# TensorE issue order in the mixer: the per-block state-space steps, the next item's row transposes and the FFN work beside them

A Trainium2 kernel in raw Bass, reviewed for correctness before it was run.

## The reference

~~~python
import numpy as np
import jax
import jax.numpy as jnp
def _softmax(x, axis=-1):
    return jax.nn.softmax(x, axis=axis)
def _gelu(x):
    return jax.nn.gelu(x, approximate=True)
def _silu(x):
    return jax.nn.silu(x)
def _sigmoid(x):
    return jax.nn.sigmoid(x)
def _layernorm(x, axis=-1, eps=1e-05):
    m = jnp.mean(x, axis=axis, keepdims=True)
    v = jnp.var(x, axis=axis, keepdims=True)
    return (x - m) / jnp.sqrt(v + eps)
def _scatter_add(tgt, idx, src, axis=0):
    return tgt.at[idx].add(src)
def _segment_sum(src, seg, n):
    return jax.ops.segment_sum(src, seg, n)
kernel_name = 'mk_macaron_d1_jaxref_r4_623bad'
def setup_inputs(seed: int=0):
    np.random.seed(seed)
    _w = jnp.asarray
    def _L0_attn_setup():
        import jax, jax.numpy as jnp
        import numpy as np
        from jax import lax
        HIDDEN = 512
        INTER = 1024
        NHEADS = 64
        HEADDIM = INTER // NHEADS
        STATE = 128
        NGROUPS = 1
        CONVK = 4
        CHUNK = 64
        CONV_DIM = INTER + 2 * NGROUPS * STATE
        EPS = 1e-05
        DT_MIN, DT_MAX = (0.0, 100.0)
        def _segsum(x):
            l = x.shape[-1]
            xx = jnp.broadcast_to(x[..., None], x.shape + (l,))
            m1 = jnp.tril(jnp.ones((l, l), bool), -1)
            s = jnp.cumsum(jnp.where(m1, xx, 0.0), axis=-2)
            m2 = jnp.tril(jnp.ones((l, l), bool), 0)
            return jnp.where(m2, s, -jnp.inf)
        key = jax.random.key(seed)
        ks = jax.random.split(key, 4)
        B, S = (1, 1024)
        std = 0.02
        return {'hidden_states': jax.random.normal(ks[0], (B, S, HIDDEN), jnp.float32), 'in_proj_w': jax.random.normal(ks[1], (INTER + CONV_DIM + NHEADS, HIDDEN), jnp.float32) * std, 'conv_w': jax.random.normal(ks[2], (CONV_DIM, 1, CONVK), jnp.float32) * std, 'conv_b': jnp.zeros((CONV_DIM,), jnp.float32), 'dt_bias': jnp.ones((NHEADS,), jnp.float32), 'A_log': jnp.log(jnp.arange(1, NHEADS + 1, dtype=jnp.float32)), 'D': jnp.ones((NHEADS,), jnp.float32), 'norm_w': jnp.ones((INTER,), jnp.float32), 'out_proj_w': jax.random.normal(ks[3], (HIDDEN, INTER), jnp.float32) * std}
    _L0_attn_in = _L0_attn_setup()
    def _L0_ffn_setup():
        import jax, jax.numpy as jnp
        import numpy as np
        HIDDEN = 512
        INTER = 2048
        SCALE = 64.0
        def fwht(x):
            orig_shape = x.shape
            n = orig_shape[-1]
            x = x.reshape(-1, n)
            h = 1
            while h < n:
                x = x.reshape(-1, n // (2 * h), 2, h)
                a, b = (x[:, :, 0, :], x[:, :, 1, :])
                x = jnp.stack([a + b, a - b], axis=2).reshape(-1, n)
                h *= 2
            return (x / jnp.sqrt(jnp.asarray(n, x.dtype))).reshape(orig_shape)
        key = jax.random.key(seed)
        ks = jax.random.split(key, 8)
        inp = jax.random.normal(ks[0], (4, 512, HIDDEN), dtype=jnp.float32)
        SU_ug = jnp.where(jax.random.bernoulli(ks[1], 0.5, (HIDDEN,)), 1.0, -1.0).astype(jnp.float32)
        SU_dp = jnp.where(jax.random.bernoulli(ks[2], 0.5, (INTER,)), 1.0, -1.0).astype(jnp.float32)
        Wscale_ug = jax.random.uniform(ks[3], (2 * INTER,), jnp.float32, 0.5, 1.5)
        Wscale_dp = jax.random.uniform(ks[4], (HIDDEN,), jnp.float32, 0.5, 1.5)
        W_up = jax.random.normal(ks[5], (INTER, HIDDEN), dtype=jnp.float32) * 0.02
        W_gate = jax.random.normal(ks[6], (INTER, HIDDEN), dtype=jnp.float32) * 0.02
        W_down = jax.random.normal(ks[7], (HIDDEN, INTER), dtype=jnp.float32) * 0.02
        return {'input': inp, 'SU_ug': SU_ug, 'SU_dp': SU_dp, 'Wscale_ug': Wscale_ug, 'Wscale_dp': Wscale_dp, 'W_up': W_up, 'W_gate': W_gate, 'W_down': W_down}
    _L0_ffn_in = _L0_ffn_setup()
    _d = {'L0_attn_hidden_states': _L0_attn_in['hidden_states'], 'L0_attn_in_proj_w': _L0_attn_in['in_proj_w'], 'L0_attn_conv_w': _L0_attn_in['conv_w'], 'L0_attn_conv_b': _L0_attn_in['conv_b'], 'L0_attn_dt_bias': _L0_attn_in['dt_bias'], 'L0_attn_A_log': _L0_attn_in['A_log'], 'L0_attn_D': _L0_attn_in['D'], 'L0_attn_norm_w': _L0_attn_in['norm_w'], 'L0_attn_out_proj_w': _L0_attn_in['out_proj_w'], 'L0_ffn_SU_ug': _L0_ffn_in['SU_ug'], 'L0_ffn_SU_dp': _L0_ffn_in['SU_dp'], 'L0_ffn_Wscale_ug': _L0_ffn_in['Wscale_ug'], 'L0_ffn_Wscale_dp': _L0_ffn_in['Wscale_dp'], 'L0_ffn_W_up': _L0_ffn_in['W_up'], 'L0_ffn_W_gate': _L0_ffn_in['W_gate'], 'L0_ffn_W_down': _L0_ffn_in['W_down']}
    _x0 = _d['L0_attn_hidden_states']
    _d['L0_attn_hidden_states'] = jax.random.normal(jax.random.fold_in(jax.random.key(seed), 1), (4, 512, 512), dtype=_x0.dtype)
    del _x0
    return _d
def reference(L0_attn_hidden_states, L0_attn_in_proj_w, L0_attn_conv_w, L0_attn_conv_b, L0_attn_dt_bias, L0_attn_A_log, L0_attn_D, L0_attn_norm_w, L0_attn_out_proj_w, L0_ffn_SU_ug, L0_ffn_SU_dp, L0_ffn_Wscale_ug, L0_ffn_Wscale_dp, L0_ffn_W_up, L0_ffn_W_gate, L0_ffn_W_down):
    def _L0_attn_ref(hidden_states, in_proj_w, conv_w, conv_b, dt_bias, A_log, D, norm_w, out_proj_w):
        import jax, jax.numpy as jnp
        import numpy as np
        from jax import lax
        HIDDEN = 512
        INTER = 1024
        NHEADS = 64
        HEADDIM = INTER // NHEADS
        STATE = 128
        NGROUPS = 1
        CONVK = 4
        CHUNK = 64
        CONV_DIM = INTER + 2 * NGROUPS * STATE
        EPS = 1e-05
        DT_MIN, DT_MAX = (0.0, 100.0)
        def _segsum(x):
            l = x.shape[-1]
            xx = jnp.broadcast_to(x[..., None], x.shape + (l,))
            m1 = jnp.tril(jnp.ones((l, l), bool), -1)
            s = jnp.cumsum(jnp.where(m1, xx, 0.0), axis=-2)
            m2 = jnp.tril(jnp.ones((l, l), bool), 0)
            return jnp.where(m2, s, -jnp.inf)
        Bsz, S, _ = hidden_states.shape
        proj = hidden_states @ in_proj_w.T
        gate, xBC, dt = jnp.split(proj, [INTER, INTER + CONV_DIM], axis=-1)
        xBC_t = xBC.transpose(0, 2, 1)
        xBC_t = lax.conv_general_dilated(xBC_t, conv_w, (1,), [(CONVK - 1, 0)], dimension_numbers=('NCH', 'OIH', 'NCH'), feature_group_count=CONV_DIM)
        xBC = jax.nn.silu((xBC_t + conv_b[None, :, None]).transpose(0, 2, 1))
        x, Bmat, Cmat = jnp.split(xBC, [INTER, INTER + NGROUPS * STATE], axis=-1)
        A = -jnp.exp(A_log.astype(jnp.float32))
        dt = jnp.clip(jax.nn.softplus(dt + dt_bias), DT_MIN, DT_MAX)
        x = x.reshape(Bsz, S, NHEADS, HEADDIM).astype(jnp.float32)
        Bmat = jnp.tile(Bmat.reshape(Bsz, S, NGROUPS, STATE).astype(jnp.float32), (1, 1, NHEADS // NGROUPS, 1))
        Cmat = jnp.tile(Cmat.reshape(Bsz, S, NGROUPS, STATE).astype(jnp.float32), (1, 1, NHEADS // NGROUPS, 1))
        pad = (CHUNK - S % CHUNK) % CHUNK
        D_res = D[..., None] * jnp.pad(x, ((0, 0), (0, pad), (0, 0), (0, 0)))
        x = x * dt[..., None]
        Adt = A * dt
        def chunk(t):
            t = jnp.pad(t, ((0, 0), (0, pad)) + ((0, 0),) * (t.ndim - 2))
            return t.reshape(t.shape[0], -1, CHUNK, *t.shape[2:])
        x_c, A_c, B_c, C_c = (chunk(x), chunk(Adt), chunk(Bmat), chunk(Cmat))
        A_c = A_c.transpose(0, 3, 1, 2)
        A_cum = jnp.cumsum(A_c, axis=-1)
        L = jnp.exp(_segsum(A_c))
        G = jnp.einsum('bclhn,bcshn->bclsh', C_c, B_c)
        M = G * L.transpose(0, 2, 3, 4, 1)
        Y_diag = jnp.einsum('bclsh,bcshp->bclhp', M, x_c)
        decay_states = jnp.exp(A_cum[..., -1:] - A_cum)
        B_decay = B_c * decay_states.transpose(0, 2, 3, 1)[..., None]
        states = jnp.einsum('bclhn,bclhp->bchpn', B_decay, x_c)
        states = jnp.concatenate([jnp.zeros_like(states[:, :1]), states], axis=1)
        decay_chunk = jnp.exp(_segsum(jnp.pad(A_cum[..., -1], ((0, 0), (0, 0), (1, 0)))))
        new_states = jnp.einsum('bhzj,bjhpn->bzhpn', decay_chunk, states)
        states = new_states[:, :-1]
        state_decay_out = jnp.exp(A_cum).transpose(0, 2, 3, 1)
        Y_off = jnp.einsum('bclhn,bchpn->bclhp', C_c, states) * state_decay_out[..., None]
        y = (Y_diag + Y_off).reshape(Bsz, -1, NHEADS, HEADDIM) + D_res
        y = y[:, :S].reshape(Bsz, S, INTER)
        y = y * jax.nn.silu(gate)
        var = jnp.mean(jnp.square(y), axis=-1, keepdims=True)
        y = y * lax.rsqrt(var + EPS) * norm_w
        return y @ out_proj_w.T
    def _L0_ffn_ref(input, SU_ug, SU_dp, Wscale_ug, Wscale_dp, W_up, W_gate, W_down):
        import jax, jax.numpy as jnp
        import numpy as np
        HIDDEN = 512
        INTER = 2048
        SCALE = 64.0
        def fwht(x):
            orig_shape = x.shape
            n = orig_shape[-1]
            x = x.reshape(-1, n)
            h = 1
            while h < n:
                x = x.reshape(-1, n // (2 * h), 2, h)
                a, b = (x[:, :, 0, :], x[:, :, 1, :])
                x = jnp.stack([a + b, a - b], axis=2).reshape(-1, n)
                h *= 2
            return (x / jnp.sqrt(jnp.asarray(n, x.dtype))).reshape(orig_shape)
        n = SU_ug.shape[0]
        x = input.reshape(-1, n)
        x = fwht(x * SU_ug) / SCALE
        x_up = x @ W_up.T * (Wscale_ug[:INTER] * SCALE)
        x_gate = x @ W_gate.T * (Wscale_ug[INTER:] * SCALE)
        x = jax.nn.silu(x_gate) * x_up
        x = fwht(x * SU_dp) / SCALE
        x = x @ W_down.T * (Wscale_dp * SCALE)
        return x.reshape(input.shape)
    x = L0_attn_hidden_states
    x = x + 0.5 * _L0_ffn_ref(_layernorm(x, axis=-1), L0_ffn_SU_ug, L0_ffn_SU_dp, L0_ffn_Wscale_ug, L0_ffn_Wscale_dp, L0_ffn_W_up, L0_ffn_W_gate, L0_ffn_W_down)
    x = x + _L0_attn_ref(_layernorm(x, axis=-1), L0_attn_in_proj_w, L0_attn_conv_w, L0_attn_conv_b, L0_attn_dt_bias, L0_attn_A_log, L0_attn_D, L0_attn_norm_w, L0_attn_out_proj_w)
    x = x + 0.5 * _L0_ffn_ref(_layernorm(x, axis=-1), L0_ffn_SU_ug, L0_ffn_SU_dp, L0_ffn_Wscale_ug, L0_ffn_Wscale_dp, L0_ffn_W_up, L0_ffn_W_gate, L0_ffn_W_down)
    return x
_drawn_inputs = setup_inputs
def setup_inputs(seed=0):
    import zlib
    import numpy as np
    out = dict(_drawn_inputs(seed))
    spreads = {'L0_attn_conv_b': (0.0, 0.1),
     'L0_attn_dt_bias': (1.0, 0.2),
     'L0_attn_D': (1.0, 0.2),
     'L0_attn_norm_w': (1.0, 0.2)}
    factors = {}
    for name, (base, spread) in spreads.items():
        noise = np.random.default_rng([zlib.crc32(name.encode()), seed]).standard_normal(out[name].shape)
        drawn = base * np.exp(spread * noise) if base else spread * noise
        out[name] = jnp.asarray(drawn.astype(out[name].dtype))
    for name, factor in factors.items():
        out[name] = (out[name] * factor).astype(out[name].dtype)
    return out
~~~

## The kernel before

This version passed the check below.

Parts that the change does not touch are left out, as marked.

~~~python
from contextlib import ExitStack
import math
import numpy as np
import concourse.bass as bass
from concourse import mybir
F32 = mybir.dt.float32
F32R = mybir.dt.float32r
ALU = mybir.AluOpType
ACT = mybir.ActivationFunctionType
P = 128
BATCH, SEQ, HID = 4, 512, 512
TOK = BATCH * SEQ
NT = TOK // P
KH = HID // P
FF = 2048
CH = 256
NC = FF // CH
FB = FF // P
TPG = 512 // P
INTER, STATE, HEADS, HDIM = 1024, 128, 64, 16
NB = INTER // P
HPB = P // HDIM
NIN = 2 * NB + 3
BI_B, BI_C, BI_DT = 2 * NB, 2 * NB + 1, 2 * NB + 2
NCK = SEQ // P
EPS = 1e-5
C_H, C_I4, C_I2, C_END = 0, P, 2 * P, 2 * P + HEADS
_c = np.cumsum([0, KH, FB, 1, 1, NB, 40, 10, NB, HID]).tolist()
P_SUG, P_SUD, P_ALOG, P_DTB, P_D, P_CW, P_CB, P_NW, P_WDP, P_END = _c
PASSES = ((0, 0), (0, 1), (1, 0))
# ... lines 31 to 48 left out
def program(nc, x, wug, wsc, wdn, win, wout, cst, par, out):
    ug_s = nc.dram_tensor("ug_split", [NC, P, 2 * KH * 2 * CH], F32, kind="Internal").ap()
    dn_s = nc.dram_tensor("dn_split", [NC, P, 2 * 2 * HID], F32, kind="Internal").ap()
    in_s = nc.dram_tensor("in_split", [NIN + 1, P, 2 * HID], F32, kind="Internal").ap()
    out_s = nc.dram_tensor("out_split", [NB, P, 2 * HID], F32, kind="Internal").ap()
    mid_s = nc.dram_tensor("down_half", [FB, P, HID], F32, kind="Internal").ap()
    cum_m = nc.dram_tensor("cum_move", [NB, 2 * HPB, SEQ], F32, kind="Internal").ap()
    cum_s = nc.dram_tensor("cum_stay", [2, SEQ // 64, HEADS, 64], F32, kind="Internal").ap()
    with ExitStack() as ctx:
        res = ctx.enter_context(nc.sbuf_tensor("res", [P, NT, HID], F32))
        cs = ctx.enter_context(nc.sbuf_tensor("cs", [P, C_END], F32))
        pr = ctx.enter_context(nc.sbuf_tensor("pr", [P, P_WDP], F32))
        sug = ctx.enter_context(nc.sbuf_tensor("sug", [P, KH], F32))
        sud = ctx.enter_context(nc.sbuf_tensor("sud", [P, FB], F32))
        acol = ctx.enter_context(nc.sbuf_tensor("acol", [P, 1], F32))
        i2r = ctx.enter_context(nc.sbuf_tensor("i2r", [P, HEADS], F32R))
        ones = ctx.enter_context(nc.sbuf_tensor("ones", [P, P], F32))
        xn = ctx.enter_context(nc.sbuf_tensor("xn", [P, TPG, HID], F32))
        with nc.sbuf_tensor("raw", [P, 2, KH, 2 * CH], F32) as raw:
            pass
        fxT = ctx.enter_context(nc.sbuf_tensor("fxT", [P, 2, KH, SEQ], F32R))
        with nc.sbuf_tensor("draw", [P, 2, 2, HID], F32) as draw:
            pass
        wi = [ctx.enter_context(nc.sbuf_tensor(f"wi{i}", [P, 2, KH, P], F32R)) for i in range(2)]
        with nc.sbuf_tensor("last", [P, 2, HID], F32) as last:
            pass
        with nc.sbuf_tensor("parts", [P, 3, 2, HID], F32R) as parts:
            pass
        wj = [ctx.enter_context(nc.sbuf_tensor(f"wj{i}", [P, 2, KH, P], F32R)) for i in range(3)]
        xT = ctx.enter_context(nc.sbuf_tensor("xT", [P, 2, KH, SEQ], F32R))
        sc = ctx.enter_context(nc.sbuf_tensor("sc", [P, NC, 4], F32))
        gate = ctx.enter_context(nc.semaphore("gate"))
        projected = ctx.enter_context(nc.semaphore("projected"))
        wi_full = [ctx.enter_context(nc.semaphore(f"wi_full{i}")) for i in range(2)]
        wj_full = [ctx.enter_context(nc.semaphore(f"wj_full{i}")) for i in range(3)]
        banks = [ctx.enter_context(nc.psum_tensor(f"bank{i}", [P, 512], F32)) for i in range(8)]
# ... lines 85 to 121 left out
def begin(nc, s, x, wug, wsc, wdn, win, wout, cst, par, ug_s, dn_s, in_s, out_s, mid_s):
# ... lines 123 to 125 left out
    UNITS = 2 * NC
    PQ = P // FB
# ... lines 128 to 143 left out
    with ExitStack() as ctx:
        def sb(name, shape, dt=F32):
            return ctx.enter_context(nc.sbuf_tensor(f"b_{name}", shape, dt))
        def sem(name):
            return ctx.enter_context(nc.semaphore(f"b_{name}"))
# ... lines 149 to 168 left out
        U, D, T = banks[0:4], banks[4:8], banks[6:8]
        H, I = cs[:, C_H:C_H + P], cs[:, C_I4:C_I4 + P]
# ... lines 171 to 180 left out
        def copies(i):
            return len([n for n in range(i) if not by_vector(n)])
        def scaled_before(i):
            return len([n for n in range(i) if by_vector(n)])
# ... lines 185 to 314 left out
        def _(pool):
            def butterflies(c, second):
                r = raw[:, c % 2]
                if not second:
                    pool.wait_ge(s_fr[c % 2], 16 * (c // 2 + 1))
                    wait(pool, s_fb, 4 * (c - 1))
# ... lines 321 to 724 left out
def mixer(nc, s, ug_s, dn_s, wsc, in_s, out_s, cum_m, cum_s, out):
# ... lines 726 to 728 left out
    LCONV = 2 + NB
    LGATE = 1 + NB
    QL = 64
    NK = SEQ // QL
    NS = NK - 1
    NPC = SEQ // P
    QUADS = HPB // 2
    ROWS = 2 * HPB + 2 * NK
    NEVER = float(2 ** 80)
    HALF = P // 2
    NPAIR = NB // 2
    ITEMS = BATCH + 2
    order = [BI_DT, BI_B, BI_C] + [i for b in range(NB) for i in (NB + b, b)]
    with ExitStack() as ctx:
        def sb(name, shape, dt=F32):
            return ctx.enter_context(nc.sbuf_tensor(f"m_{name}", shape, dt))
        def sem(name):
            return ctx.enter_context(nc.semaphore(f"ms_{name}"))
# ... lines 747 to 760 left out
        L = sb("L", [P, 2, 4, SEQ])
# ... lines 762 to 779 left out
        PB, A, Y, X, S, F = banks[0], banks[1], banks[2], banks[3], banks[4:6], banks[6:8]
        O = S[0]
        I = cs[:, C_I4:C_I4 + P]
# ... lines 783 to 827 left out
        def _(sp):
# ... lines 829 to 876 left out
            for q in range(ITEMS):
                mix, more, other = q < BATCH, q < BATCH - 1, q < ITEMS - 1
                m0 = NIN * q + 3
                for b in range(NB):
                    at, end = NC * q + b, b == NB - 1
                    if not mix:
                        if 4 * at + 5 < 4 * NC * ITEMS:
                            load_up(4 * at + 5)
# ... lines 885 to 892 left out
                    if mix and (b < NB - 2 or more):
                        load_in(m0 + 2 * (b + 2) if not end else m0 + 2 * NB + 2)
                    if at:
                        load_up(4 * at + 4)
                    load_up(4 * at + 5)
                    if mix and not end:
                        heads(q, b + 1)
                    if mix and (b < NB - 2 or more):
                        load_in(m0 + 2 * (b + 2) + 1 if not end else m0 + 2 * NB + 3)
                    load_up(4 * at + 6)
                    if 0 <= last_pair(q, b) < NPAIR * BATCH - 1:
                        load_out(last_pair(q, b) + 1)
                    if not end:
                        load_up(4 * at + 7)
                if q == BATCH - 1:
# ... lines 908 to 926 left out
        def _(pe):
# ... lines 928 to 952 left out
            def in_part(to, w, ks):
# ... lines 954 to 956 left out
                return ins
            def turn_tile(q, i):
                pe.wait_ge(s_xn, TPG * (q - 1) + i + 1)
                if i == 0:
# ... lines 961 to 965 left out
                ins.then_inc(s_tr, 1)
            def beside_turn(i, t):
                mixed = min(i, BATCH)
                pe.wait_ge(s_fxn, before_item(i) + t + 1)
# ... lines 970 to 996 left out
            def gate0(at, pairs):
                if pairs:
                    pe.wait_ge(s_oa, TPG * pairs - 1)
                elif opens(at):
                    wait(pe, s_acc, TPG * at)
                else:
                    pe.wait_ge(s_sil, 2 * at)
                half_up(4 * at, F[1]).then_inc(s_g, 1)
            def up0(at):
                wait(pe, s_acc, TPG * at - 1)
                half_up(4 * at + 1, F[0]).then_inc(s_u, 1)
            def gate1(at):
                if not opens(at):
                    pe.wait_ge(s_acc, TPG * at)
                pe.wait_ge(s_sil, 2 * at + 1)
                half_up(4 * at + 2, F[1]).then_inc(s_g, 1)
            def up1(at):
                pe.wait_ge(s_h, 2 * at + 1)
                half_up(4 * at + 3, F[0]).then_inc(s_u, 1)
            def down(at, t, pairs=0):
                if t == 0:
                    pe.wait_ge(s_wd, 16 * (at + 1))
                    pe.wait_ge(s_hi, 2 * at + 2)
                    pe.wait_ge(s_lo, 2 * at + 2)
                    pe.wait_ge(s_h, 2 * at + 2)
                    wait(pe, s_oa, TPG * pairs)
                elif t == 1:
                    pe.wait_ge(s_sil, 2 * at + 2 if closes(at) else 2 * at + 3)
                else:
                    pe.wait_ge(s_acc, TPG * at + t - 1)
                for j in range(2):
                    for n, (a, b) in enumerate(PASSES):
                        ins = pe.matmul(F[t % 2][:], hb[:, a, j, ck(t)], wd[:, b, j, :], start=(j == 0 and n == 0), stop=(j == 1 and n == 2))
                ins.then_inc(s_d, 1)
            def down_last(at):
                pe.wait_ge(s_wd, 16 * (at + 1))
                for j in range(2):
                    pe.wait_ge(s_hi, 2 * at + j + 1)
                    pe.wait_ge(s_lo, 2 * at + j + 1)
                    for t in range(TPG):
                        for n, (a, b) in enumerate(PASSES):
                            ins = pe.matmul(end_bank(t)[:], hb[:, a, j, ck(t)], wd[:, b, j, :], start=(j == 0 and n == 0), stop=(j == 1 and n == 2))
                        if j:
                            ins.then_inc(s_d, 1)
            def out_proj(pair, at):
                pe.wait_ge(s_wo, 32 * (pair + 1))
                pe.wait_ge(s_yl, 2 * (pair + 1))
                for t in range(TPG):
                    if t >= 2:
                        pe.wait_ge(s_oa, TPG * pair + t - 1)
                    elif t == 0:
                        pe.wait_ge(s_sil, 2 * at + 2)
                    else:
                        pe.wait_ge(s_h, 2 * at + 2)
                    for i in range(2):
                        for n, (a, b) in enumerate(PASSES):
                            ins = pe.matmul(F[1 - t % 2][:], yh[:, (2 * pair + i) % 4, a, ck(t)], wout[i][:, b, :],
                                            start=(i == 0 and n == 0), stop=(i == 1 and n == 2))
                    ins.then_inc(s_op, 1)
            def sums(q):
                pe.wait_ge(s_ss, (NB - 1) * (q + 1))
                pe.wait_ge(s_z, NB * (q + 1) + (1 if q < BATCH - 1 else 0))
                for t in range(TPG):
                    ins = pe.matmul(O[:, t:t + 1], ss[:, ck(t)], ones[:, 0:1], start=True, stop=True)
                ins.then_inc(s_V, 1)
            def decay(q, b, j):
                if j == 0:
                    pe.wait_ge(s_ld, 32 * (NB * q + b + 1))
                    pe.wait_ge(s_dc, q + 1)
                wait(pe, s_L, QUADS * (NB * q + b) + j)
                pe.matmul(A[:], stn[:, j, :], mvg[:], start=True, stop=True).then_inc(s_A, 1)
            def x_rows(q, b):
                pe.wait_ge(s_xcv, LCONV * q + 2 + b + 1)
                if b == 0:
                    pe.wait_ge(s_gt, q + 1)
                else:
                    pe.wait_ge(s_ex, NB * q + b)
                for i in range(NPC):
                    ins = pe.transpose(X[:, ck(i)], xc[:, b % 2, ck(i)], I)
                ins.then_inc(s_X, 1)
            def ydiag(q, b):
                wait(pe, s_y, NB * q + b)
                pe.wait_ge(s_dd, q + 1)
                pe.wait_ge(s_xp, NB * q + b + 1)
                pe.wait_ge(s_mv, NB * q + b + 1)
                pe.wait_ge(s_mp, NB * q + b + 1)
                for k in range(NK):
                    for j in range(QUADS):
                        ins = pe.matmul(Y[32 * j:32 * j + 32, cq(k)], xp[:, k, 32 * j:32 * j + 32], L[:, b % 2, j, cq(k)],
                                        start=True, stop=True)
                ins.then_inc(s_Y, 1)
            def new_states(q, b):
                pe.wait_ge(s_xd, NB * q + b + 1)
                if b == 0:
                    pe.wait_ge(s_bt, q + 1)
                    wait(pe, s_fxlo, TPG * q)
                else:
                    pe.wait_ge(s_z, NB * q + b)
                    if b == 1:
                        wait(pe, s_v, q)
                for k in range(NS):
                    i, at = k // 2, half(k % 2)
                    ins = pe.matmul(S[k % 2][:, ck(i)], Bt[at, i, :], xd[at, i, :], start=True, stop=True)
                ins.then_inc(s_S, 1)
            def times_start(q, b):
                pe.wait_ge(s_ix, NB * q + b + 1)
                pe.wait_ge(s_xd, NB * q + b + 1)
                pe.matmul(X[:], i2x[:, b % 2, :], aS[:], start=True, stop=True).then_inc(s_E, 1)
            def from_states(q, b):
                pe.wait_ge(s_st, NB * q + b + 1)
                for k in range(1, NK):
                    ins = pe.matmul(O[:, cq(k)], sta[:, k - 1, :], Cf[:, cq(k)], start=True, stop=True)
                ins.then_inc(s_O, 1)
            def products(q):
                pe.wait_ge(s_xcv, LCONV * q + 2)
                wait(pe, s_fxlo, TPG * q)
                for k in range(NK):
                    for e in range(2):
                        ins = pe.matmul(X[half(e), cq(k)], Bf[:, cq(k)], Cf[:, cq(k)], start=True, stop=True)
                ins.then_inc(s_G, 1)
            def turn_b(q):
                pe.wait_ge(s_xcv, LCONV * q + 1)
                wait(pe, s_fxlo, TPG * (q - 1) + 3)
                for i in range(NPC):
                    ins = pe.transpose(S[0][:, ck(i)], Bf[:, ck(i)], I)
                ins.then_inc(s_B, 1)
            def ends_out(q):
                pe.wait_ge(s_dg, q + 1)
                wait(pe, s_fxlo, TPG * (q - 1) + 3)
                wait(pe, s_L, QUADS * NB * q)
                pe.matmul(A[:, 0:(NS - 1) * HEADS], ones[0:HEADS, :], dg[:].rearrange("p k h -> p (k h)"),
                          start=True, stop=True).then_inc(s_dgx, 1)
            def turn_d(q):
                pe.wait_ge(s_w, q + 1)
                wait(pe, s_y, NB * q)
                for i, rows in enumerate((dtf, de)):
                    for k in range(NPC):
                        at = HEADS * (NPC * i + k)
                        ins = pe.transpose(Y[:, at:at + HEADS], rows[0:HEADS, ck(k)], cs[0:HEADS, C_I4:C_I4 + HEADS])
                ins.then_inc(s_D, 1)
            in_proj(0, 1)
            up0(0)
            in_proj(0, 2)
            gate1(0)
            in_proj(0, 3)
            in_proj(0, 4, 0)
            ends_out(0)
            in_proj(0, 4, 1)
            turn_b(0)
            up1(0)
            products(0)
            turn_d(0)
            pe.wait_ge(s_c0, 3)
            pe.wait_ge(s_z0, 4)
            for q in range(BATCH):
                more = q < BATCH - 1
                for b in range(NB):
                    at = NC * q + b
                    end = b == NB - 1
                    pair = last_pair(q, b)
                    x_rows(q, b)
                    decay(q, b, 0)
                    if at == 0:
                        in_proj(q, 5, 0)
                        decay(q, b, 1)
                        in_proj(q, 5, 1)
                        decay(q, b, 2)
                        new_states(q, b)
                        decay(q, b, 3)
                    elif b == 0:
                        in_proj(q, 5, 0)
                        decay(q, b, 1)
                        in_proj(q, 5, 1)
                        decay(q, b, 2)
                        new_states(q, b)
                        decay(q, b, 3)
                        up0(at)
                    else:
                        down(at - 1, 0, last_pair(q, b - 1) + 1)
                        if end:
                            turn_tile(q + 1, 0)
                        down(at - 1, 1)
                        decay(q, b, 1)
                        down(at - 1, 2)
                        if end:
                            turn_tile(q + 1, 1)
                        decay(q, b, 2)
                        down(at - 1, 3)
                        if end:
                            turn_tile(q + 1, 2)
                        decay(q, b, 3)
                        if b == 1 and q:
                            sums(q - 1)
                        if not end:
                            in_proj(q, 5 + 2 * b)
                    if b:
                        new_states(q, b)
                    if end:
                        turn_tile(q + 1, 3)
                    times_start(q, b)
                    if b:
                        up0(at)
                    if end and more:
                        in_proj(q + 1, 0)
                    if at:
                        gate1(at)
                    if at == 0:
                        gate0(at + 1, 0)
                    ydiag(q, b)
                    from_states(q, b)
                    if not end:
                        in_proj(q, 6 + 2 * b)
                    elif more:
                        in_proj(q + 1, 1)
                    if at:
                        up1(at)
                    if pair >= 0:
                        out_proj(pair, at)
                    if at and (not end or not more):
                        gate0(at + 1, pair + 1)
                if not more:
                    continue
                at = NC * q + NB - 1
                in_proj(q + 1, 2)
                beside_turn(q + 1, 0)
                down(at, 0, NPAIR * (q + 1) - 1)
                beside_turn(q + 1, 1)
                down(at, 1)
                beside_turn(q + 1, 2)
                down(at, 2)
                beside_turn(q + 1, 3)
                down(at, 3)
                in_proj(q + 1, 3)
                products(q + 1)
                turn_b(q + 1)
                gate0(at + 1, 0)
                ends_out(q + 1)
                in_proj(q + 1, 4)
                turn_d(q + 1)
            for at in range(NC * BATCH, NC * ITEMS):
                q, b = at // NC, at % NC
                pair = last_pair(q, b)
                down(at - 1, 0, last_pair(q, b - 1) + 1 if b else NPAIR * BATCH - 1 if q == BATCH else 0)
                down(at - 1, 1)
                if q == BATCH and b == 1:
                    sums(q - 1)
                down(at - 1, 2)
                down(at - 1, 3)
                up0(at)
                gate1(at)
                if q == BATCH and b == 6:
                    for t in range(TPG):
                        beside_turn(q + 1, t)
                up1(at)
                if pair >= 0:
                    out_proj(pair, at)
                if at < NC * ITEMS - 1:
                    gate0(at + 1, pair + 1)
            down_last(NC * ITEMS - 1)
        @block.scalar
        def _(act):
            def raw(q, n, col):
                at = (1, 2)[n] if n < 2 else 3 + 2 * (n - 2)
                act.wait_ge(s_in, NIN * q + at + 1)
                if (q, n) != (0, 2):
                    wait(act, s_xcv, LCONV * q + n)
                w = P_CW + 4 * col
                act.activation(conv_tile(q, n), bank_of(q, at)[:], ACT.Identity, scale=pr[:, w + 3:w + 4],
                               bias=pr[:, P_CB + col:P_CB + col + 1]).then_inc(s_rw, 1)
            def conv_silu(q, n, dst):
                act.wait_ge(s_cv, LCONV * q + n + 1)
                act.activation(dst, conv_tile(q, n), ACT.Silu).then_inc(s_xcv, 1)
            def b_silu(q):
                wait(act, s_mv, NB * q)
                wait(act, s_mp, NB * q)
                conv_silu(q, 0, Bf[:])
            def c_silu(q):
                wait(act, s_O, NB * q)
                conv_silu(q, 1, Cf[:])
            def x_silu(q, b):
                wait(act, s_X, NB * q + b - 1)
                wait(act, s_y, NB * q + b - 1)
                conv_silu(q, 2 + b, xc[:, b % 2, :])
            def gate(q, b):
                act.wait_ge(s_in, NIN * q + 5 + 2 * b)
                wait(act, s_yf, NB * q + b - 1)
                act.activation(zs[:, b % 2, :], PB[:], ACT.Silu).then_inc(s_pev, 1)
            def turn_tile(q, i):
                act.wait_ge(s_tr, TPG * (q - 1) + i + 1)
                act.wait_ge(s_in, NIN * q)
                act.copy(xT[:, 0, :, ck(i)], PB[:].rearrange("p (k n) -> p k n", k=KH)).then_inc(s_xhi, 1)
            def beside_turn(i, t):
                act.wait_ge(s_ftr, before_item(i) + t + 1)
                act.wait_ge(s_u, 2 * NC * min(i, BATCH))
                act.copy(fxT[:, 0, :, ck(t)], beside_bank(i, t)[:].rearrange("p (k n) -> p k n", k=KH)).then_inc(s_fxhi, 1)
            def silu(at, j):
                act.wait_ge(s_g, 2 * at + j + 1)
                wait(act, s_lo, 2 * at - 1 + j)
                act.activation(hf[:, j, :], F[1][:], ACT.Silu, scale=sc[:, at % NC, j:j + 1]).then_inc(s_sil, 1)
            def hidden_high(at, j):
                act.wait_ge(s_h, 2 * at + j + 1)
                wait(act, s_d, TPG * at)
                act.copy(hb[:, 0, j, :], hf[:, j, :]).then_inc(s_hi, 1)
            def decay_exp(q, b, j):
                act.wait_ge(s_A, QUADS * (NB * q + b) + j + 1)
                if j == 0:
                    wait(act, s_Y, NB * q + b - 1)
                    if b == 0:
                        act.wait_ge(s_D, q + 1)
                act.activation(L[:, b % 2, j, :], A[:], ACT.Exp).then_inc(s_L, 1)
            def times(q, b):
                act.wait_ge(s_E, NB * q + b + 1)
                wait(act, s_yf, NB * q + b)
                act.activation(ex[:], X[:], ACT.Exp).then_inc(s_ex, 1)
            def high(q, b):
                act.wait_ge(s_yf, NB * q + b + 1)
                if NB * q + b >= 4:
                    act.wait_ge(s_op, TPG * ((NB * q + b - 4) // 2 + 1))
                act.copy(yh[:, b % 4, 0, :], y[:, b % 2, :]).then_inc(s_yh, 1)
            def square(q, b):
                act.wait_ge(s_yl, NB * q + b + 1)
                if b == 0:
                    wait(act, s_V, q)
                    act.activation(ss[:], y[:, 0, :], ACT.Square).then_inc(s_sq, 1)
                else:
                    act.activation(y[:, b % 2, :], y[:, b % 2, :], ACT.Square).then_inc(s_sq, 1)
            def step_in(q):
                act.wait_ge(s_in, NIN * q + 1)
                wait(act, s_dg, q)
                wait(act, s_ce, q)
                wait(act, s_as, q)
                act.activation(du[:], PB[:], ACT.Identity, bias=pr[:, P_DTB:P_DTB + 1]).then_inc(s_pev, 1)
            def step_exp(q):
                act.wait_ge(s_nu, q + 1)
                act.activation(de, de, ACT.Exp).then_inc(s_e, 1)
            def step_ln(q):
                act.wait_ge(s_dw, q + 1)
                act.activation(dl, dw, ACT.Ln).then_inc(s_ln, 1)
            def step_inverse(q):
                act.wait_ge(s_ln, q + 1)
                act.activation(dtf, dl, ACT.Exp, scale=-1.0).then_inc(s_iw, 1)
            def row(q, i):
                act.wait_ge(s_ms, q)
                if i < 2:
                    wait(act, s_ftr, TPG * (q - 1) - 1 + i)
                else:
                    act.wait_ge(s_tr, TPG * (q - 1) + i - 1)
                act.activation(xn[:, i % 2, :], tiles(q)[i], ACT.Identity, bias=mv[:, 0, 1, i:i + 1],
                               scale=mv[:, 0, 3, i:i + 1]).then_inc(s_xn, 1)
            def beside_row(i, t):
                act.wait_ge(s_fs, min(i, BATCH))
                if i == ITEMS - 1:
                    act.wait_ge(s_Y, NB * BATCH)
                elif t < 2:
                    act.wait_ge(s_tr, TPG * i)
                else:
                    act.wait_ge(s_ftr, before_item(i) + t - 1)
                act.activation(beside_tile(i, t), tiles(i + BATCH)[t], ACT.Identity, bias=mv[:, 1, 1, t:t + 1],
                               scale=mv[:, 1, 3, t:t + 1]).then_inc(s_fxn, 1)
            def sums_high(q):
                act.wait_ge(s_cu, q + 1)
                wait(act, s_E, NB * q)
                act.activation(aS[:], du[:], ACT.Copy, scale=acol[:, 0:1]).then_inc(s_ah, 1)
            def to_end(q):
                act.wait_ge(s_ce, q + 1)
                act.activation(de[0:HEADS, :], de[0:HEADS, :], ACT.Exp, scale=acol[0:HEADS, 0:1]).then_inc(s_xe, 1)
            def b_rows(q):
                act.wait_ge(s_B, q + 1)
                wait(act, s_S, NB * q)
                act.copy(Bt[:].rearrange("p c n -> p (c n)"), S[0][:]).then_inc(s_bt, 1)
            def end_decays(q):
                act.wait_ge(s_dgx, q + 1)
                wait(act, s_st, NB * q)
                act.activation(dc[:], A[:, 0:(NS - 1) * HEADS], ACT.Exp).then_inc(s_dc, 1)
            silu(0, 0)
            step_in(0)
            step_exp(0)
            raw(0, 0, NB)
            step_ln(0)
            step_inverse(0)
            b_silu(0)
            raw(0, 1, NB + 1)
            silu(0, 1)
            sums_high(0)
            raw(0, 2, 0)
            to_end(0)
            end_decays(0)
            c_silu(0)
            b_rows(0)
            gate(0, 0)
            x_silu(0, 0)
            hidden_high(0, 0)
            hidden_high(0, 1)
            for q in range(BATCH):
                more = q < BATCH - 1
                for b in range(NB):
                    at = NC * q + b
                    end = b == NB - 1
                    older = (q, b - 1) if b else (q - 1, NB - 1) if q else None
                    for j in range(QUADS):
                        decay_exp(q, b, j)
                        if end:
                            turn_tile(q + 1, j)
                            if j < 2:
                                row(q + 1, j + 2)
                    if older:
                        high(*older)
                    if not end:
                        raw(q, 3 + b, b + 1)
                    times(q, b)
                    if at:
                        hidden_high(at, 0)
                    if end and more:
                        step_in(q + 1)
                    if older:
                        square(*older)
                    if end and more:
                        step_exp(q + 1)
                        raw(q + 1, 0, NB)
                    if at:
                        silu(at, 1)
                    if not end:
                        x_silu(q, b + 1)
                        gate(q, b + 1)
                    elif more:
                        b_silu(q + 1)
                    if at:
                        hidden_high(at, 1)
                    if not end or not more:
                        silu(at + 1, 0)
                    if b == NB - 2:
                        row(q + 1, 0)
                        row(q + 1, 1)
                if not more:
                    continue
                beside_row(q + 1, 0)
# ... lines 1433 to 1435 left out
                raw(q + 1, 1, NB + 1)
                beside_turn(q + 1, 0)
                beside_row(q + 1, 2)
                beside_turn(q + 1, 1)
                beside_row(q + 1, 3)
                c_silu(q + 1)
                beside_turn(q + 1, 2)
                beside_turn(q + 1, 3)
                sums_high(q + 1)
                to_end(q + 1)
# ... lines 1446 to 1451 left out
            for at in range(NC * BATCH, NC * ITEMS):
# ... lines 1453 to 1465 left out
                if q == BATCH and b == 6:
                    for t in range(TPG):
                        beside_turn(q + 1, t)
        @block.vector
        def _(dve):
# ... lines 1471 to 1473 left out
            def bias(slot, done):
                dve.scalar_tensor_tensor(mv[:, slot, 1, :], mv[:, slot, 0, :], -1.0, mv[:, slot, 3, :],
                                         ALU.mult, ALU.mult).then_inc(done, 1)
            def turn_tile(q, i):
                dve.wait_ge(s_xhi, TPG * (q - 1) + i + 1)
                dve.tensor_tensor(xT[:, 1, :, ck(i)], PB[:].rearrange("p (k n) -> p k n", k=KH),
                                  xT[:, 0, :, ck(i)].bitcast(F32), ALU.subtract).then_inc(s_xlo, 1)
            def beside_turn(i, t):
                dve.wait_ge(s_fxhi, before_item(i) + t + 1)
                to = fxT
# ... lines 1484 to 1641 left out
            for q in range(BATCH):
# ... lines 1643 to 1645 left out
                for b in range(NB):
                    at = NC * q + b
                    end = b == NB - 1
                    pair = last_pair(q, b)
                    scaled(q, b)
                    if b:
                        add_down(at - 1, 0)
                    if end:
                        turn_tile(q + 1, 0)
                    scaled_end(q, b)
                    if b:
                        add_down(at - 1, 1)
                    times_g(q, b, 0)
                    if at == 0:
                        hidden_low(at, 0)
                    if end:
                        turn_tile(q + 1, 1)
                    if b:
                        add_down(at - 1, 2)
                    if not end:
                        times_g(q, b, 1)
                    if at == 0:
                        hidden_low(at, 1)
                    if end:
                        turn_tile(q + 1, 2)
                    if b:
                        add_down(at - 1, 3)
                    times_g(q, b, 2)
                    if b == 1 and q:
                        keep_sums(q - 1)
                    if end:
                        turn_tile(q + 1, 3)
                    if b == 4 and more:
                        next(other)
                    if b == 6:
                        next(following)
                    states(q, b)
                    if not end:
                        conv(q, 3 + b, b + 1)
                    if at:
                        hidden(at, 0)
                        hidden_low(at, 0)
                    if end and more:
                        step_abs(q + 1)
                        step_one(q + 1)
                        step_rest(q + 1)
                    within(q, b)
                    carried(q, b)
                    if end and more:
                        conv(q + 1, 0, NB)
                    if b == 1 and q:
# ... lines 1697 to 1713 left out
                    if pair >= 0:
                        for t in range(1, TPG):
                            add_out(pair, t)
                if not more:
                    continue
                at = NC * q + NB - 1
                step_out(q + 1)
                conv(q + 1, 1, NB + 1)
                add_down(at, 0)
                beside_turn(q + 1, 0)
                add_down(at, 1)
                beside_turn(q + 1, 1)
                add_down(at, 2)
                beside_turn(q + 1, 2)
                run_sums(q + 1)
                beside_turn(q + 1, 3)
                add_down(at, 3)
                sums_low(q + 1)
# ... lines 1732 to 1736 left out
            for at in range(NC * BATCH, NC * ITEMS):
# ... lines 1738 to 1745 left out
                if q == BATCH and b == NB - 1:
                    for t in range(TPG):
                        beside_turn(q + 1, t)
                hidden(at, 0)
                hidden_low(at, 0)
# ... lines 1751 to 1830 left out
def kernel(**inputs):
    import concourse.bacc as _bacc
    from concourse.bass_utils import run_bass_kernel_spmd as _run
    I = {k.split("_", 1)[1]: np.asarray(v) for k, v in inputs.items()}
# ... lines 1835 to 1837 left out
    def rows(wT):
        K, N = wT.shape
# ... lines 1840 to 1853 left out
    cst = np.concatenate([had, np.tile(eye, (1, 4)), np.tile(np.eye(HEADS, dtype=f), (2, 1))], 1)
    par = np.concatenate([
        cols(I["ffn_SU_ug"]), cols(I["ffn_SU_dp"]),
        np.tile(I["attn_A_log"], 2)[:, None], np.tile(I["attn_dt_bias"], 2)[:, None],
# ... lines 1858 to 1863 left out
    args = [nc.dram_tensor(k, v.shape, F32, kind="ExternalInput").ap() for k, v in arrays.items()]
    args.append(nc.dram_tensor("out", (TOK, HID), F32, kind="ExternalOutput").ap())
# ... lines 1866 to 1869 left out
~~~

## The change

The change reorders the TensorE queue in the mixer so that results which ScalarE, VectorE and GpSimd wait for come earlier. The row transposes of block `b + 1` go at the end of trip `b`, and `ydiag` goes ahead of the up and gate matmuls. The first `turn_tile` of the next batch item goes into trip `NB - 2`, and the `beside_turn` calls are issued in pairs around the `down` matmuls. No arithmetic, buffer or semaphore count changes; only the order of issue on one engine does.

~~~diff
--- before.py
+++ after.py
@@ -1153,9 +1153,10 @@
                 for b in range(NB):
                     at = NC * q + b
                     end = b == NB - 1
                     pair = last_pair(q, b)
-                    x_rows(q, b)
+                    if b == 0:
+                        x_rows(q, b)
                     decay(q, b, 0)
                     if at == 0:
                         in_proj(q, 5, 0)
                         decay(q, b, 1)
@@ -1172,10 +1173,8 @@
                         decay(q, b, 3)
                         up0(at)
                     else:
                         down(at - 1, 0, last_pair(q, b - 1) + 1)
-                        if end:
-                            turn_tile(q + 1, 0)
                         down(at - 1, 1)
                         decay(q, b, 1)
                         down(at - 1, 2)
                         if end:
@@ -1193,18 +1192,24 @@
                         new_states(q, b)
                     if end:
                         turn_tile(q + 1, 3)
                     times_start(q, b)
+                    if at:
+                        ydiag(q, b)
                     if b:
                         up0(at)
                     if end and more:
                         in_proj(q + 1, 0)
                     if at:
                         gate1(at)
                     if at == 0:
                         gate0(at + 1, 0)
-                    ydiag(q, b)
+                        ydiag(q, b)
                     from_states(q, b)
+                    if not end:
+                        x_rows(q, b + 1)
+                    if b == NB - 2:
+                        turn_tile(q + 1, 0)
                     if not end:
                         in_proj(q, 6 + 2 * b)
                     elif more:
                         in_proj(q + 1, 1)
@@ -1218,14 +1223,14 @@
                     continue
                 at = NC * q + NB - 1
                 in_proj(q + 1, 2)
                 beside_turn(q + 1, 0)
+                beside_turn(q + 1, 1)
                 down(at, 0, NPAIR * (q + 1) - 1)
-                beside_turn(q + 1, 1)
                 down(at, 1)
                 beside_turn(q + 1, 2)
+                beside_turn(q + 1, 3)
                 down(at, 2)
-                beside_turn(q + 1, 3)
                 down(at, 3)
                 in_proj(q + 1, 3)
                 products(q + 1)
                 turn_b(q + 1)
~~~

## The check

The check is the build for the chip, then a run in the instruction-level simulator with its race detector on. The run must end, and the outputs must be finite and agree with the reference within bounds. The ways it can end:

A. it passes
B. a data race: two accesses to the same memory (SBUF, PSUM or DRAM) that nothing orders, a PSUM bank conflict among them
C. a semaphore race: a wait that different increments can meet, or an increment or clear that is not ordered with a wait and can change what the wait sees
D. deadlock or hang: instructions wait on each other for ever, whether the build finds the cycle, the simulator stops, or the run times out
E. NaN or inf turns up in an output or on the way
F. wrong values: finite, but they differ from the reference by more than the check allows
G. a read of memory that was never written or still holds another tile's data, or an access out of bounds
H. the build refuses the kernel: no space, an operand or instruction that the hardware rules do not allow, or a check of the builder such as low-precision accumulation
I. the chip stops the program with an error

## The review, before the run

Only the TensorE program changes, so each moved call needs two checks. Its waits must be met by work that does not itself need later TensorE work. Its banks must be free at the new place.

**`turn_tile(q + 1, 0)` in trip `NB - 2` (least trust).** It now stands after `x_rows(q, b + 1)` and before `in_proj(q, 6 + 2 * b)`. Take q = 0, b = 6.
- TensorE: `turn_tile(1, 0)` begins with `pe.wait_ge(s_xn, TPG * (q - 1) + i + 1)`, which is s_xn >= 1.
- In the code shown, s_xn is raised only by ScalarE's `row`. `row(1, 0)` is issued under `if b == NB - 2:` at the very end of ScalarE's trip 6.
- Before that `row`, the same ScalarE trip runs `x_silu(0, 7)`, `gate(0, 7)`, `hidden_high(6, 1)` and `silu(7, 0)`.
- `gate(0, 7)` waits `s_in >= NIN * q + 5 + 2 * b` = 0 + 5 + 14 = 19.
- The `raw` waits (`NIN * q + at + 1`) show one s_in increment per projection index. Value 19 therefore needs index 18, the last of `NIN` = 19.
- Index 18 is `in_proj(0, 6 + 2 * 6)`, which TensorE now issues after `turn_tile(1, 0)`. Only indices 0 to 17 have run, so s_in stands at 18.

TensorE waits for `row(1, 0)`, which is queued behind `gate(0, 7)`, which waits for a projection queued behind TensorE's wait. The cycle closes on quoted lines alone. Two more ScalarE calls before `row` also need later TensorE work. `hidden_high(6, 1)` needs s_h >= 14, hence `up1(6)`. `silu(7, 0)` needs s_g >= 15, hence `gate0(7)`.

In the old order, `turn_tile(q + 1, 0)` came in trip 7 after `down(at - 1, 0)`. By then trip 6's projection, `up1` and `gate0` had all been issued, so ScalarE could reach `row`.

**PB under the same move.** Even with rows made earlier, this place is wrong. ScalarE's `gate` and `turn_tile` both read `PB[:]`. The transposed tile would go into PB before `in_proj(q, 18)` writes the same bank. ScalarE's `turn_tile` waits `s_in >= NIN * q` (called with q + 1), which is after that projection. A free-bank wait in the omitted lines would either block as well or allow the overwrite.

**`x_rows(q, b + 1)` at the end of trip b: safe.**
- X: `s_ex >= NB*q + b + 1` means `times(q, b)` has read the bank. `times_start` had already waited on s_xd before overwriting it.
- xc: `s_xcv` needs `x_silu(q, b + 1)`. That needs `conv(q, 3 + b, b + 1)`, hence `raw` on index 5 + 2b, issued earlier in the trip.
- ScalarE's `silu(at, 1)`, ahead of it, needs `gate1(at)`, which still precedes. `hidden_high(at, 0)` needs `up0(at)`, which also precedes.
- `gate(q, b + 1)` comes after `x_silu` on ScalarE, so this call alone makes no cycle.

**`ydiag` before `up0`: no visible problem.** It waits on s_y, s_dd, s_xp, s_mv and s_mp. VectorE's `times_g(q, b, 2)` follows `add_down(at - 1, 3)` and the first three decays, all fed by earlier TensorE work. GpSimd's s_mp side is not shown. L reuse is still guarded by s_Y in `decay_exp`, and from trip 1 onward `ydiag` keeps its place ahead of `from_states`.

**`beside_turn` pairs around `down`.** These come after trip 7 of an item. `beside_bank` and some waits are omitted, so they cannot be fully closed, but execution does not get that far.

**Shapes, dtypes, numerics.** Operands and accumulation flags are unchanged. Trips 0 to 5 show no newly unordered access, so a stop at trip 6 should be the first failure.

Chances: A 2%, B 4%, C 1%, D 90%, E 0.5%, F 1.5%, G 0.5%, H 0.3%, I 0.2%.

Forecast: D.

## The result

The version deadlocked.

~~~text
DeadlockException: Deadlock detected!
simulate(): machine quiescent with 10 timeline(s) still parked — deadlock:
  core 0 I-13276: parked on SemWait { wait: SyncWait { sync_type: semaphore, id: 101, ant_name: Some("projected"), wait_mode: sem_ge_imm, wait_value: Some(19), wait_reg: None }, receive_overhead_ns: 4 }
  core 0 I-15408: parked on SemWait { wait: SyncWait { sync_type: semaphore, id: 231, ant_name: Some("ms_fu"), wait_mode: sem_ge_imm, wait_value: Some(14), wait_reg: None }, receive_overhead_ns: 7 }
  core 0 I-15410: parked on DeviceAcquire { device: Engine { engine: DVE, component: WAIT_STAGE }, role: OTHER, parts: DeviceParts { mask: 65535, mode: 0 } }
  core 0 I-15412: parked on DeviceAcquire { device: Engine { engine: DVE, component: WAIT_STAGE }, role: OTHER, parts: DeviceParts { mask: 65535, mode: 0 } }
  core 0 I-18398: parked on SemWait { wait: SyncWait { sync_type: semaphore, id: 195, ant_name: Some("ms_L"), wait_mode: sem_ge_imm, wait_value: Some(30), wait_reg: None }, receive_overhead_ns: 35 }
  core 0 I-18400: parked on DeviceAcquire { device: Engine { engine: Pool, component: WAIT_STAGE }, role: OTHER, parts: DeviceParts { mask: 65535, mode: 0 } }
  core 0 I-18402: parked on DeviceAcquire { device: Engine { engine: Pool, component: WAIT_STAGE }, role: OTHER, parts: DeviceParts { mask: 65535, mode: 0 } }
  core 0 I-18404: parked on DeviceAcquire { device: Engine { engine: Pool, component: WAIT_STAGE }, role: OTHER, parts: DeviceParts { mask: 65535, mode: 0 } }
  core 0 I-3644: parked on SemWait { wait: SyncWait { sync_type: semaphore, id: 101, ant_name: Some("projected"), wait_mode: sem_ge_imm, wait_value: Some(19), wait_reg: None }, receive_overhead_ns: 0 }
  core 0 I-5728: parked on SemWait { wait: SyncWait { sync_type: semaphore, id: 166, ant_name: Some("ms_xn"), wait_mode: sem_ge_imm, wait_value: Some(1), wait_reg: None }, receive_overhead_ns: 12 }
  Core 0: ACT waits for PE, PE waits for ACT.
  Core 0: ACT is stuck at I-13276 (EventSemaphore, just before kernel.py:1288): projected (Sem101) is 18 and must be >= 19. PE I-5746 (Matmult, kernel.py:956) would add 1, but comes 17 instructions after I-5728, where PE is stuck; 57 more instructions would add to it.
  Core 0: PE is stuck at I-5728 (EventSemaphore, just before kernel.py:965): ms_xn (Sem166) is 0 and must be >= 1. ACT I-13285 (Activation, kernel.py:1349) would add 1, but comes 6 instructions after I-13276, where ACT is stuck; 15 more instructions would add to it.
[cut]
~~~

## The repair

A later version passed the same check. Against the failing version:

~~~diff
--- before.py
+++ after.py
@@ -1148,19 +1148,19 @@
             turn_d(0)
             pe.wait_ge(s_c0, 3)
             pe.wait_ge(s_z0, 4)
             for q in range(BATCH):
                 more = q < BATCH - 1
                 for b in range(NB):
                     at = NC * q + b
                     end = b == NB - 1
                     pair = last_pair(q, b)
-                    if b == 0:
+                    if b == 0 or at == 1:
                         x_rows(q, b)
                     decay(q, b, 0)
                     if at == 0:
                         in_proj(q, 5, 0)
                         decay(q, b, 1)
                         in_proj(q, 5, 1)
                         decay(q, b, 2)
                         new_states(q, b)
                         decay(q, b, 3)
@@ -1168,18 +1168,20 @@
                         in_proj(q, 5, 0)
                         decay(q, b, 1)
                         in_proj(q, 5, 1)
                         decay(q, b, 2)
                         new_states(q, b)
                         decay(q, b, 3)
                         up0(at)
                     else:
                         down(at - 1, 0, last_pair(q, b - 1) + 1)
+                        if end:
+                            turn_tile(q + 1, 0)
                         down(at - 1, 1)
                         decay(q, b, 1)
                         down(at - 1, 2)
                         if end:
                             turn_tile(q + 1, 1)
                         decay(q, b, 2)
                         down(at - 1, 3)
                         if end:
                             turn_tile(q + 1, 2)
@@ -1187,34 +1189,33 @@
                         if b == 1 and q:
                             sums(q - 1)
                         if not end:
                             in_proj(q, 5 + 2 * b)
                     if b:
                         new_states(q, b)
                     if end:
                         turn_tile(q + 1, 3)
                     times_start(q, b)
-                    if at:
+                    if at and not end:
                         ydiag(q, b)
                     if b:
                         up0(at)
                     if end and more:
                         in_proj(q + 1, 0)
                     if at:
                         gate1(at)
                     if at == 0:
                         gate0(at + 1, 0)
+                    if at == 0 or end:
                         ydiag(q, b)
                     from_states(q, b)
-                    if not end:
+                    if at and not end:
                         x_rows(q, b + 1)
-                    if b == NB - 2:
-                        turn_tile(q + 1, 0)
                     if not end:
                         in_proj(q, 6 + 2 * b)
                     elif more:
                         in_proj(q + 1, 1)
                     if at:
                         up1(at)
                     if pair >= 0:
                         out_proj(pair, at)
                     if at and (not end or not more):
@@ -1403,31 +1404,35 @@
                         if end:
                             turn_tile(q + 1, j)
                             if j < 2:
                                 row(q + 1, j + 2)
                     if older:
                         high(*older)
                     if not end:
                         raw(q, 3 + b, b + 1)
                     times(q, b)
+                    if at and not end:
+                        silu(at, 1)
+                        x_silu(q, b + 1)
                     if at:
                         hidden_high(at, 0)
                     if end and more:
                         step_in(q + 1)
                     if older:
                         square(*older)
                     if end and more:
                         step_exp(q + 1)
                         raw(q + 1, 0, NB)
-                    if at:
+                    if at == 0:
+                        x_silu(q, b + 1)
+                    elif end:
                         silu(at, 1)
                     if not end:
-                        x_silu(q, b + 1)
                         gate(q, b + 1)
                     elif more:
                         b_silu(q + 1)
                     if at:
                         hidden_high(at, 1)
                     if not end or not more:
                         silu(at + 1, 0)
                     if b == NB - 2:
                         row(q + 1, 0)
~~~

## Which parts matter

Each of these was run through the same check:

- only the part of the repair at lines 1157 to 1157 (from `if b == 0:`) of the failing version: failed with a data race ("PsumBankConflict: PSUM bank conflict (core 0): DVE READ(bank3) and the earlier PE WRITE(bank3) both use PSUM bank 3, partitions 0-31, and nothing orders them: the earlier instruction is PE instruction #1554 and engine DVE is only synchronized with PE instructions through #1538. Two engines may not access one 2048-byte PSUM bank within the same 32-partition quadrant at the same time, reads included and whether or not their bytes overlap (here partitions 0-127 on PE and 0-63 on DVE): the bank is one single-ported RAM per partition and the hardware does not")
- only the part of the repair at lines 1412 to 1412 (from `if at:`) of the failing version: failed with a data race ("RaceCondition: Single-core race (core 0) / WRITE(xn) without proper synchronization with prior op WRITE(xn) which is Activation instruction #259, but this WRITE is only synchronized with Activation instructions through #257. / Prior Instruction I-13073 : ACT Activation wait:S[ms_flo]>=2 out=[dt.float32@xn_set+1536:[[2048, 128], [1, 512]]] in=[dt.float32@bank7_set:[[512, 128], [1, 512]], 0, dt.float32@sc_set+5:[[32, 128], [1, 1]], 0] func=ActivationFunctionType.Silu  update:S[ms_fsil]++1")
- the repair without its part at lines 1196 to 1196 (from `if at:`) of the failing version: failed with a data race ("PsumBankConflict: PSUM bank conflict (core 0): DVE READ(bank2) and the earlier PE WRITE(bank2) both use PSUM bank 2, partitions 0-31, and nothing orders them: the earlier instruction is PE instruction #2653 and engine DVE is only synchronized with PE instructions through #2612. Two engines may not access one 2048-byte PSUM bank within the same 32-partition quadrant at the same time, reads included and whether or not their bytes overlap (here partitions 0-31 on PE and 0-127 on DVE): the bank is one single-ported RAM per partition and the hardware does not")
- the repair without its part at lines 1206 to 1211 (from `ydiag(q, b)`) of the failing version: failed with a data race ("PsumBankConflict: PSUM bank conflict (core 0): DVE READ(bank3) and the earlier PE WRITE(bank3) both use PSUM bank 3, partitions 0-31, and nothing orders them: the earlier instruction is PE instruction #1554 and engine DVE is only synchronized with PE instructions through #1538. Two engines may not access one 2048-byte PSUM bank within the same 32-partition quadrant at the same time, reads included and whether or not their bytes overlap (here partitions 0-127 on PE and 0-63 on DVE): the bank is one single-ported RAM per partition and the hardware does not")
- the repair without its part at lines 1421 to 1424 (from `if at:`) of the failing version: failed with a data race ("RaceCondition: Single-core race (core 0) / WRITE(xn) without proper synchronization with prior op WRITE(xn) which is Activation instruction #259, but this WRITE is only synchronized with Activation instructions through #257. / Prior Instruction I-13073 : ACT Activation wait:S[ms_flo]>=2 out=[dt.float32@xn_set+1536:[[2048, 128], [1, 512]]] in=[dt.float32@bank7_set:[[512, 128], [1, 512]], 0, dt.float32@sc_set+5:[[32, 128], [1, 1]], 0] func=ActivationFunctionType.Silu  update:S[ms_fsil]++1")
- only the part of the repair at lines 1177 to 1177 (from `down(at - 1, 1)`) of the failing version: deadlocked, as before

## Why

**The fault.** The failing version issues the first row transpose of the next batch item one trip too early on TensorE:

`if b == NB - 2:` / `turn_tile(q + 1, 0)`

It stands ahead of `in_proj(q, 6 + 2 * b)`. Take q = 0, b = 6.

- TensorE order: `x_rows(0, 7)`, `turn_tile(1, 0)`, `in_proj(0, 18)`, `up1(6)`, `out_proj` if a pair is due, `gate0(7)`.
- ScalarE order: `x_silu(0, 7)`, `gate(0, 7)`, `hidden_high(6, 1)`, `silu(7, 0)`, `row(1, 0)`.

The holder of each missing increment stands behind the other engine's wait.

- TensorE's `turn_tile(1, 0)` waits for `s_xn` >= TPG * 0 + 0 + 1 = 1. The first increment is in `row(1, 0)`, behind `gate(0, 7)`.
- `gate(0, 7)` waits for `s_in` >= 0 + 5 + 14 = 19. Indices 0 to 17 have run, so the value is 18. The nineteenth increment is `in_proj(0, 18)`, behind `turn_tile(1, 0)`.

The tool reports the same pair: `projected (Sem101) is 18 and must be >= 19` and `ms_xn (Sem166) is 0 and must be >= 1`. Its totals fit. There are 19 * 4 = 76 projections, so 58 are left, the named one and "57 more". There are 4 * 4 = 16 `row` calls, the named one and "15 more". The blocked ScalarE wait comes before the first `row`, so it is `gate(0, 7)`; ScalarE's own `turn_tile`, which also waits for 19, comes after it.

The VectorE wait on `ms_fu` >= 14 fits `up1(6)`, the fourteenth up half, which is also behind the blocked call. The GpSimd wait on `ms_L` >= 30 lies beyond 4 * 7 = 28, so it needs trip 7.

**The repair.** Two parts concern the cycle. One puts `if end: turn_tile(q + 1, 0)` back after `down(at - 1, 0, ...)`. The other, at lines 1206 to 1211, deletes the early call. By trip 7 TensorE has issued `in_proj(0, 18)`, `up1(6)` and `gate0(7)`, so ScalarE can reach `row(1, 0)`. That is a cure: the cycle is gone.

Adding the late call alone deadlocked as before, because the early one stayed. The deletion was never run by itself.

The other runs show which parts belong together. Each stopped on a race, all but the run without 1196 before trip 6, so those do not test the deadlock.

- `or at == 1` alone, and the repair without 1206 to 1211, issue `x_rows(0, 1)` both at the end of trip 0 and at the start of trip 1. Both stop on the same bank 3 conflict; bank 3 is X.
- The repair without 1196 issues `ydiag` twice in the last trip. It stops on bank 2, which is Y.
- Line 1412 alone, and the repair without 1421 to 1424, issue `silu(1, 1)` twice: the printed instruction waits for `ms_flo` >= 2 and reads `sc` element 5 = 1 * 4 + 1. The second write of that slot is the race.

The ScalarE moves leave `gate` ahead of `row`, so they do not touch this cycle. The move of `x_rows(0, 1)` is not needed for it either, since TensorE passed that call before it stopped. The pairs of `beside_turn` calls, and `ydiag` ahead of `up0` in trips 1 to 6 of an item, stay in the passing version and are not the cause.

**Smallest repair (not run).** Delete the call under `if b == NB - 2:` and restore the one under `if end:`.

**Not settled.** The failing run never reached trip 7. Whether `ydiag` ahead of `up0` there would have caused a second failure, and whether the two-part repair passes alone, no run shows. The line that parks I-3644 is not identified either.

## On a chip

It would hang on a chip too, because each engine's queue is blocked at a wait whose increment stands behind the other's wait. The Trainium skill's page "Debugging Trainium Hangs" lists an unsatisfiable set of semaphore waits as a cause of hangs, and its page "TensorE: Matmul & The Clock Gate" says that matmuls stay in program order, so `in_proj` could not overtake the blocked transposes. No chip run is shown.

## The review in hindsight

The review named the cause and chose the right letter. The step that decided it was placing both queues in order for q = 0, b = 6 and counting: "Index 18 is `in_proj(0, 6 + 2 * 6)`, which TensorE now issues after `turn_tile(1, 0)`. Only indices 0 to 17 have run, so s_in stands at 18." The tool printed the same 18 against 19 and 0 against 1.

It also followed the wait to its first producer, `row(1, 0)` at the very end of ScalarE's trip 6, and listed what ScalarE must get through first. The call that it found safe, `x_rows(q, b + 1)`, did run through trips 0 to 6 without a hang.

Its passage on `ydiag` saw no visible problem, left GpSimd's side open and did not treat the last trip of an item by itself. The failing run stopped before that trip, the repair moves that one call back, and the run without 1196 issued it twice there, so nothing shown settles that trip.

## What to carry to other kernels

When a call that waits is moved earlier in one engine's queue, find the exact instruction that makes its increment on the other engine. Then list every wait ahead of that instruction, and check that none needs work which the move has left behind the new wait. Do this with numbers at the trip where a loop hands over to the next item, where a call may have crossed a trip boundary. When a call is moved, take out the old place and put in the new one together: in the runs above, half-moves that issued a call twice raced, and adding the late transpose without deleting the early one still deadlocked.
